# A change to a kernel

A Trainium2 kernel in raw Bass. Each change is traced through the code before it is run; then its result is given, and at the end why.

## The inputs

From the reference program:

~~~python
kernel_name = 'mk_vit_tower_cls_d1_tok_img768_r4_e5889c'
~~~

The reference program's inputs, by name, type and shape:

~~~text
x: float32 [32, 3, 128, 128]
cls_tok: float32 [1, 1, 192]
L0_tok_W_proj: float32 [192, 768]
L0_tok_b_proj: float32 [192]
L0_attn_W_Q: float32 [12, 192, 64]
L0_attn_b_Q: float32 [12, 64]
L0_attn_W_K: float32 [12, 192, 64]
L0_attn_b_K: float32 [12, 64]
L0_attn_W_V: float32 [12, 192, 64]
L0_attn_b_V: float32 [12, 64]
L0_attn_W_O: float32 [12, 64, 192]
L0_attn_b_O: float32 [192]
L0_ffn_gate_weight: float32 [8, 192]
L0_ffn_gate_bias: float32 [8]
L0_ffn_w1: float32 [8, 128, 192]
L0_ffn_w2: float32 [8, 192, 128]
L0_ffn_w3: float32 [8, 128, 192]
L0_ffn_sw1: float32 [128, 192]
L0_ffn_sw2: float32 [192, 128]
L0_ffn_sw3: float32 [128, 192]
~~~

## The kernel

This version passes the check below. Parts that the changes do not touch are left out, as marked.

~~~python
from contextlib import ExitStack
import concourse.bass as bass
from concourse import mybir
F32 = mybir.dt.float32
F32R = mybir.dt.float32r
ALU = mybir.AluOpType
ACT = mybir.ActivationFunctionType
AX_X = mybir.AxisListType.X
P = 128
HUGE = 3.0e38
IGNORE = -100000.0
LN_EPS = 1e-05
SUM_EPS = 1e-06
class Signal:
    def __init__(self, sem, per_group, before=0):
        self.sem, self.per_group, self.before = sem, per_group, before
    def at(self, g, n):
        return g * self.per_group + (self.before + n)
def vit_tower(nc, xt, w_proj, w_qkv, w_o, w_gate, w_ffn, w_2, b_proj, b_q, b_k, b_v, b_o,
              gate_bias, cls_tok, out):
    NG, _, KC, TG = xt.shape
    D = w_proj.shape[2]
    DR = D - P
    HP = w_o.shape[1]
    DH = 64
    HD = HP * P
    NE = w_2.shape[1]
    NR = NE - 1
    NQ = DH
    NK = NQ + 1
    IMG = TG // NQ
    NT = TG // P
    SC = 2 * NK
    NH2 = HP // 2
    VR = 64
# ... lines 36 to 38 left out
    with ExitStack() as ctx:
        def sb(name, shape, dt=F32):
            return ctx.enter_context(nc.sbuf_tensor(name, shape, dt))
        def sem(name):
            return ctx.enter_context(nc.semaphore(name))
        bank = [ctx.enter_context(nc.psum_tensor(f"bank{i}", [P, 512], F32)) for i in range(8)]
# ... lines 45 to 47 left out
        wproj = sb("wproj", [P, KC, D])
        wo = sb("wo", [P, HP, D])
        w2 = sb("w2", [P, NE, D])
        NW = w_qkv.shape[1]
        qkv_a = sb("qkv_a", [P, 2, NW], F32R)
        qkv_d = sb("qkv_d", [P, 2, NW], F32R)
        NF = w_ffn.shape[1]
        ffn_a = sb("ffn_a", [P, 2, NF], F32R)
        ffn_d = sb("ffn_d", [P, 2, NF], F32R)
        gate_a = sb("gate_a", [P, 2, NR], F32R)
        gate_d = sb("gate_d", [P, 2, NR], F32R)
        gate_raw = sb("gate_raw", [P, 2, NR])
# ... lines 60 to 63 left out
        bo = sb("bo", [1, D])
        gbias = sb("gbias", [P, NR])
        ones = sb("ones", [P, 2])
        power = sb("power", [P, NT])
        eps = sb("eps", [P, NT])
        ones_row = sb("ones_row", [1, P])
        const_row = sb("const_row", [1, VR])
        vw = sb("vw", [VR, D])
        earlier = sb("earlier", [P, NR, NR])
        xg = sb("xg", [P, KC, TG])
        h0 = sb("h0", [P, NT, D])
        h1 = sb("h1", [P, NT, D])
# ... lines 76 to 85 left out
        pn = sb("pn", [P, 2, 2 * HP, NQ])
# ... lines 87 to 89 left out
        silu = sb("silu", [P, 2, TG])
        hid = sb("hid", [P, NE, TG])
        stats1 = sb("stats1", [P, NT, 6])
        mv1 = sb("mv1", [P, NT, 2])
        stats2 = sb("stats2", [P, NT, 6])
        mv2 = sb("mv2", [P, NT, 2])
        g_lg = sb("g_lg", [P, NT, 2 * NR])
        g_sc = sb("g_sc", [P, NT, NR])
# ... lines 98 to 103 left out
        cw = sb("cw", [P, NT, 40])
        cwt = sb("cwt", [40, TG], F32R)
        c_row = sb("c_row", [1, D])
        c_h1 = sb("c_h1", [1, D])
        c_xn = sb("c_xn", [1, 2 * P])
        c_stats = sb("c_stats", [1, 6])
        c_mv = sb("c_mv", [1, 2])
        c_a_hi = sb("c_a_hi", [P, 2], F32R)
# ... lines 112 to 124 stand in the diff
        consts = sem("consts")
        waited = sem("waited")
        pool_step = sem("pool_step")
        w_hi, w_lo = sem("w_hi"), sem("w_lo")
        f_hi, f_lo = sem("f_hi"), sem("f_lo")
        c_pe, c_act, c_dve, c_pool = sem("c_pe"), sem("c_act"), sem("c_dve"), sem("c_pool")
        tok_done = Signal(sem("tok_done"), NT)
        h0_done = Signal(sem("h0_done"), NT)
        ln1 = Signal(sem("ln1"), 2 * NT)
        rstd1 = Signal(sem("rstd1"), 1)
        xn1 = Signal(sem("xn1"), NT)
        x1_turned = Signal(sem("x1_turned"), 2)
        x1_hi = Signal(sem("x1_hi"), 2)
        x1_lo = Signal(sem("x1_lo"), 2)
# ... lines 139 to 149 left out
        p_kept = Signal(sem("p_kept"), 2 * NT)
# ... lines 151 to 155 left out
        rstd2 = Signal(sem("rstd2"), 1)
        xn2 = Signal(sem("xn2"), NT)
# ... lines 158 to 161 left out
        NGS = 23
        gate_step = Signal(sem("gate_step"), NGS)
# ... lines 164 to 167 left out
        f1_done = Signal(sem("f1_done"), NE)
        f3_done = Signal(sem("f3_done"), NE)
        silu_done = Signal(sem("silu_done"), NE)
        w_spread = Signal(sem("w_spread"), NR)
        f_prod = Signal(sem("f_prod"), NE)
        f_hid = Signal(sem("f_hid"), NR)
# ... lines 174 to 176 left out
        A_, D_ = slice(0, P), slice(P, D)
        EARLY = 3
        def expert(c):
            return NR if c == 0 else c - 1
# ... lines 181 to 186 stand in the diff
        def qkv_place(n):
            if n < 2 * HP:
# ... lines 189 to 191 left out
        block = ctx.enter_context(nc.Block())
        @block.sync
# ... lines 194 to 220 stand in the diff
            sp.dma_start(w2[:], w_2).then_inc(d_w2, 16)
            sp.wait_ge(tok_done.sem, tok_done.at(0, NT))
            sp.dma_start(xg[:], xt[1]).then_inc(x_loaded, 16)
            def store_group(g):
                sp.wait_ge(y_kept.sem, y_kept.at(g, 2))
                for i in range(2):
                    dst = out[bass.ds(g * IMG, IMG), 1:1 + NQ, :].rearrange(
                        "(t i) q n -> i q t n", i=2)[i]
                    sp.dma_start(dst, h1[i * NQ:(i + 1) * NQ, :, :]).then_inc(stored, 16)
            with sp.Fori(0, NG - 2) as g:
                sp.wait_ge(tok_done.sem, tok_done.at(g + 1, NT))
                sp.dma_start(xg[:], xt[bass.ds(g + 2, 1)].rearrange("a p c t -> (a p) c t")
                             ).then_inc(x_loaded, 16)
# ... lines 234 to 240 stand in the diff
        @block.gpsimd
        def _(pool):
            steps = [0]
            def step(ins, at=None):
                ins.then_inc(pool_step, 1)
                steps[0] += 1
                pool.wait_ge(pool_step, steps[0] if at is None else at)
            nc.gpsimd.memset(ones[:], 1.0)
# ... lines 249 to 257 left out
            step(nc.gpsimd.memset(ident[:], 0.0))
            step(nc.gpsimd.affine_select(out=ident[:], in_=ident[:], compare_op=ALU.not_equal, fill=1.0,
                                         base=0, pattern=[[-1, P]], channel_multiplier=1))
            nc.gpsimd.memset(const_row[:, CB:CB + 1], 1.0)
            step(nc.gpsimd.memset(pcls[:, :, :, CB:CB + 1].rearrange("p a b c -> p (a b) c"), 1.0))
            for h in range(2):
                m = causal[h * NQ:(h + 1) * NQ, 0:NQ]
# ... lines 265 to 271 stand in the diff
                                         pattern=[[-1, NR], [0, P]], channel_multiplier=1))
# ... lines 273 to 298 stand in the diff
                for t in range(NT):
                    b = t % 2
                    pool.wait_ge(s_sum.sem, s_sum.at(g, 2 * t + 2))
                    if t >= 2:
                        pool.wait_ge(p_turned.sem, p_turned.at(g, 2 * (t - 2) + 2))
                    pr = s[:, b, :].rearrange("p (n c) -> p n c", c=NK)
                    r = rsum[:, b, :]
                    nc.gpsimd.tensor_tensor(pn[:, b], pr[:, :, 0:NQ],
                                            r.unsqueeze(2).to_broadcast([P, 2 * HP, NQ]), ALU.mult)
                    nc.gpsimd.tensor_tensor(
                        pcls[:, b, :, 0:HP].rearrange("p i j -> p j i"),
                        pr[:, :, NQ].rearrange("p (j i) -> p j i", i=2),
                        r.rearrange("p (j i) -> p j i", i=2), ALU.mult).then_inc(p_done.sem, 1)
            ahead = steps[0]
            def rstd2_of(g, at):
                pool.wait_ge(ln2.sem, ln2.at(g, 2 * NT))
                rstd(mv2[:, :, 1], rstd2.sem, at)
            with pool.Fori(0, NG - 1) as g:
                group(g)
# ... lines 318 to 337 stand in the diff
                    a = pe.transpose(to_a[:, t * P:(t + 1) * P], xn[:, t, 0:P], ident[:])
                    if t == NT - 1:
                        a.then_inc(turned.sem, 1)
                    d = pe.transpose(to_d[:, t * P:(t + 1) * P], xn[:, t, P:2 * P], ident[:])
                d.then_inc(turned.sem, 1)
            def qkv(g, chunks):
                for n in chunks:
                    if n == 0:
                        pe.wait_ge(x1_hi.sem, x1_hi.at(g, 2))
                        pe.wait_ge(x1_lo.sem, x1_lo.at(g, 2))
                    dst, before = qkv_place(n)
                    if before is not None:
                        pe.wait_ge(qkv_kept.sem, qkv_kept.at(g, before + 1))
                    if n < 2 * HP:
                        parts = split_products(xa_hi[:], xa_lo[:], xd[:], qkv_a, qkv_d,
                                               slice(n * P, (n + 1) * P))
                        for i, (x, w) in enumerate(parts):
                            mm = pe.matmul(dst[:], w, x, start=(i == 0), stop=(i == 4))
# ... lines 356 to 398 left out
            def values(g, t):
# ... lines 400 to 402 left out
                for j in range(HP):
                    if j % NH2 == 0:
                        wait_apart(pe, p_kept.sem, p_kept.at(g, 2 * t + j // NH2 + 1))
                    for h in range(2):
                        for i in range(2):
# ... lines 408 to 411 left out
                            if j == HP - 1 and h == 1:
                                mm.then_inc(z_done.sem, 1)
# ... lines 414 to 419 left out
            def gate(g):
                pe.wait_ge(x2_hi.sem, x2_hi.at(g, 2))
                pe.wait_ge(x2_lo.sem, x2_lo.at(g, 2))
                for t in range(NT):
                    tok = slice(t * P, (t + 1) * P)
                    dst = bank[2][:, t * 2 * NR:(t + 1) * 2 * NR]
                    for i, (x, w) in enumerate(((xa_hi, gate_a), (xa_lo, gate_a), (xd, gate_d))):
                        mm = pe.matmul(dst, x[:, tok], w[:].rearrange("p a e -> p (a e)"),
                                       start=(i == 0), stop=(i == 2))
# ... lines 429 to 436 stand in the diff
                    if c >= 2 and n == 1:
                        pe.wait_ge(f_prod.sem, f_prod.at(g, c - 1))
                    c0 = (2 * e + n) * P
                    parts = split_products(xa_hi[:], xa_lo[:], xd[:], ffn_a, ffn_d, slice(c0, c0 + P))
                    for i, (x, w) in enumerate(parts):
                        mm = pe.matmul(bank[4 + 2 * n + c % 2][:], w, x, start=(i == 0), stop=(i == 4))
                    mm.then_inc(done.sem, 1)
# ... lines 444 to 449 left out
                pe.matmul(bank[c % 2][:], onehot[:, expert(c), :], cwt[:], start=True, stop=True
                          ).then_inc(w_spread.sem, 1)
# ... lines 452 to 457 stand in the diff
                            mm = pe.matmul(bank[3][0:40, t * P:(t + 1) * P], cw[:, t, :], ident[:],
                                           start=True, stop=True)
                        mm.then_inc(cw_turned.sem, 1)
                    if c == EARLY:
                        spread_weight(g, 1)
                        spread_weight(g, 2)
                    if c > EARLY:
                        spread_weight(g, c - EARLY + 2)
                for c in range(NE - EARLY + 2, NE):
                    spread_weight(g, c)
            def down(g):
                order = [expert(c) for c in range(NE)]
                for t in range(NT):
                    dst = bank[2 + t // 2][:, (t % 2) * D:(t % 2 + 1) * D]
                    for n, e in enumerate(order):
# ... lines 473 to 476 left out
                        mm = pe.matmul(dst, hid[:, e, t * P:(t + 1) * P], w2[:, e, :],
                                       start=(n == 0), stop=(n == NE - 1))
                    if t % 2 == 1:
                        mm.then_inc(y_done.sem, 1)
            def last(g):
                return isinstance(g, int) and g == NG - 1
            def gate_base(g, n):
                return gate_step.at(g, n) + (NGS if last(g) else 0)
            def class_columns(n):
# ... lines 486 to 525 stand in the diff
                values(g, 0)
                turn_p(g, 1)
                scores(g, 3)
                project(g, 0)
                values(g, 1)
                turn_p(g, 2)
                project(g, 1)
                values(g, 2)
# ... lines 534 to 540 stand in the diff
                return range(2 * HP + 2 * t, 2 * HP + 2 * t + 2)
            with pe.Fori(0, NG - 1) as g:
                attention(g)
                embed(g + 1, [1])
                turn(g, xn2, x2_turned, bank[0], bank[1])
                embed(g + 1, [2])
                pe.wait_ge(f_lo, 8)
                gate(g)
                embed(g + 1, [3])
                experts(g)
                pe.wait_ge(silu_done.sem, silu_done.at(g, NE))
                turn(g + 1, xn1, x1_turned, bank[4], bank[5])
                pe.wait_ge(d_w2, 16)
# ... lines 554 to 579 stand in the diff
        def _(act):
            def split_hi(g, turned, hi, from_a, from_d):
                act.wait_ge(turned.sem, turned.at(g, 1))
                nc.scalar.copy(xa_hi[:], from_a[:]).then_inc(hi.sem, 1)
                act.wait_ge(turned.sem, turned.at(g, 2))
                nc.scalar.copy(xd[:], from_d[:]).then_inc(hi.sem, 1)
            def keep_qkv(g, chunks):
                for n in chunks:
                    act.wait_ge(qkv_done.sem, qkv_done.at(g, n + 1))
                    src = qkv_place(n)[0]
                    if n < HP:
                        ins = nc.scalar.activation(q[:, n].rearrange("p t c -> p (t c)"), src[:], ACT.Identity,
                                                   bias=bq[:, n:n + 1])
                    elif n < 2 * HP:
                        ins = nc.scalar.activation(k[:, n - HP, :, 0:NQ],
                                                   src[:].rearrange("p (m c) -> p m c", c=NQ), ACT.Identity,
                                                   bias=bk[:, n - HP:n - HP + 1])
                    else:
                        t, half = divmod(n - 2 * HP, 2)
                        ins = nc.scalar.copy(v[:, t, half * (HD // 2):(half + 1) * (HD // 2)],
                                             src[:, 0:HD // 2])
                    ins.then_inc(qkv_kept.sem, 1)
            def exp(g, t):
                act.wait_ge(s_shifted.sem, s_shifted.at(g, t + 1))
                nc.scalar.activation(s[:, t % 2, :], s[:, t % 2, :], ACT.Exp).then_inc(s_exp.sem, 1)
            def keep_p(g, t):
                for half in range(2):
# ... lines 607 to 609 left out
                    nc.scalar.copy(pt[:, t % 2, half * NH2:(half + 1) * NH2, :].rearrange("p j c -> p (j c)"),
                                   bank[4 + half][:, 0:NH2 * P]).then_inc(p_kept.sem, 1)
            def keep_z(g, t):
                for i in range(2):
                    act.wait_ge(z_done.sem, z_done.at(g, 2 * t + i + 1))
                    nc.scalar.copy(q[:, :, t, i * NQ:(i + 1) * NQ],
                                   bank[6 + i][:, 0:HP * NQ].rearrange("p (j c) -> p j c", c=NQ)
# ... lines 617 to 623 stand in the diff
                keep_qkv(g, range(v0 + 4, v0 + 6))
                keep_p(g, 0)
                keep_qkv(g, range(v0 + 6, NQKV))
                exp(g, 2)
                keep_z(g, 0)
                keep_p(g, 1)
                exp(g, 3)
                keep_z(g, 1)
                keep_p(g, 2)
                keep_z(g, 2)
                keep_p(g, 3)
                keep_z(g, 3)
# ... lines 636 to 641 stand in the diff
                        act.wait_ge(f_prod.sem, f_prod.at(g, c - 1))
                    nc.scalar.activation(silu[:, c % 2, :], bank[4 + c % 2][:], ACT.Silu
                                         ).then_inc(silu_done.sem, 1)
                    if c == EARLY - 1:
                        act.wait_ge(cw_turned.sem, cw_turned.at(g, 1))
                        nc.scalar.copy(cwt[:], bank[3][0:40, :]).then_inc(cw_hi.sem, 1)
            def last(g):
# ... lines 649 to 665 stand in the diff
                split_hi(g, x2_turned, x2_hi, bank[0], bank[1])
                experts(g)
# ... lines 668 to 683 stand in the diff
            def split_lo(g, hi, lo, from_a, from_d):
                dve.wait_ge(hi.sem, hi.at(g, 1))
                nc.vector.tensor_tensor(xa_lo[:], from_a[:], xa_hi[:].bitcast(F32), ALU.subtract
                                        ).then_inc(lo.sem, 1)
                dve.wait_ge(hi.sem, hi.at(g, 2))
                nc.vector.tensor_tensor(xd[DR:P, :], from_d[DR:P, :], xd[DR:P, :].bitcast(F32),
                                        ALU.subtract).then_inc(lo.sem, 1)
            def keep_h0(g, tiles):
                for t in tiles:
                    dve.wait_ge(tok_done.sem, tok_done.at(g, t + 1))
                    nc.vector.tensor_tensor(h0[:, t, :], bank[4 + t][:, 0:D], bproj[:], ALU.add
                                            ).then_inc(h0_done.sem, 1)
                for t in tiles:
                    dve.wait_ge(h0_done.sem, h0_done.at(g, t + 1))
                    nc.vector.bn_stats(stats1[:, t, :], h0[:, t, :]).then_inc(ln1.sem, 1)
# ... lines 699 to 707 left out
            def aggregate(g, stats, mv, ln):
                wait_apart(dve, ln.sem, ln.at(g, NT))
                for t in range(NT):
                    nc.vector.bn_aggr(mv[:, t, :], stats[:, t, :]).then_inc(ln.sem, 1)
            def normalise(g, tiles, h, mv, rstd, normal):
                if tiles[0] == 0:
                    dve.wait_ge(rstd.sem, rstd.at(g, 1))
                for t in tiles:
                    m, r = mv[:, t, 0:1], mv[:, t, 1:2]
                    nc.vector.tensor_scalar(xn[:, t, 0:P], h[:, t, 0:P], m, r, ALU.subtract, ALU.mult)
                    nc.vector.tensor_scalar(
                        xn[:, t, P:2 * P].rearrange("p (a b) -> p a b", a=2),
                        h[:, t, P:D].unsqueeze(1).to_broadcast([P, 2, DR]), m, r,
                        ALU.subtract, ALU.mult).then_inc(normal.sem, 1)
# ... lines 722 to 758 left out
            def route(np, nt, logits, exp_done, at, between={}):
# ... lines 760 to 762 left out
                def step(ins):
                    ins.then_inc(gate_step.sem, 1)
                    done[0] += 1
                    if done[0] in between:
                        between[done[0]]()
                    dve.wait_ge(gate_step.sem, at(done[0]))
# ... lines 769 to 801 left out
                nc.vector.reciprocal(tot, tot).then_inc(gate_step.sem, 1)
                done[0] += 1
                return done[0], ss, tot
            def weights(np, nt, ss, tot):
                for c in (0, 32):
                    ins = nc.vector.tensor_tensor(cw[0:np, 0:nt, c:c + NR], ss,
                                                  tot.unsqueeze(2).to_broadcast([np, nt, NR]), ALU.mult)
                return ins
            def last(g):
                return isinstance(g, int) and g == NG - 1
            def gate_base(g, n):
                return gate_step.at(g, n) + (NGS if last(g) else 0)
# ... lines 814 to 820 stand in the diff
                    lambda: dve.wait_ge(g_exp.sem, g_exp.at(g, 1)), lambda n: gate_base(g, n), between)
# ... lines 822 to 827 stand in the diff
                nc.vector.tensor_tensor(cwt[32:40, :], bank[3][32:40, :], cwt[32:40, :].bitcast(F32),
                                        ALU.subtract).then_inc(cw_lo.sem, 1)
            def product(g, c):
                dve.wait_ge(silu_done.sem, silu_done.at(g, c + 1))
                dve.wait_ge(f3_done.sem, f3_done.at(g, c + 1))
                nc.vector.tensor_tensor(hid[:, expert(c), :], bank[6 + c % 2][:], silu[:, c % 2, :], ALU.mult
                                        ).then_inc(f_prod.sem, 1)
            def weigh(g, c):
# ... lines 836 to 838 left out
                nc.vector.tensor_tensor(h, bank[c % 2][:], h, ALU.mult).then_inc(f_hid.sem, 1)
            def experts(g):
                for c in range(2, NE):
                    product(g, c)
                    if c == EARLY - 1:
                        keep_weights(g)
                    if c == EARLY:
                        weigh(g, 1)
# ... lines 847 to 852 stand in the diff
                        if c in (4, 5, 6, 7):
                            normalise(g + 1, [c - 4], h0, mv1, rstd1, xn1)
                for c in range(NE - EARLY + 2, NE):
                    weigh(g, c)
            def keep_y(g):
                for half in range(2):
                    dve.wait_ge(y_done.sem, y_done.at(g, half + 1))
                    hh = h1[:, 2 * half:2 * half + 2, :]
                    nc.vector.tensor_tensor(hh, bank[2 + half][:, 0:2 * D].rearrange("p (t n) -> p t n", t=2),
                                            hh, ALU.add).then_inc(y_kept.sem, 1)
            nc.vector.memset(mv1[:], 0.0).then_inc(y_kept.sem, 2)
# ... lines 864 to 904 stand in the diff
                attention(g)
                normalise(g, range(NT), h1, mv2, rstd2, xn2)
                keep_h0(g + 1, [0, 1])
                split_lo(g, x2_hi, x2_lo, bank[0], bank[1])
                gating(g)
                experts(g)
# ... lines 911 to 937 stand in the diff
def kernel(x, cls_tok, L0_tok_W_proj, L0_tok_b_proj, L0_attn_W_Q, L0_attn_b_Q, L0_attn_W_K, L0_attn_b_K,
           L0_attn_W_V, L0_attn_b_V, L0_attn_W_O, L0_attn_b_O, L0_ffn_gate_weight, L0_ffn_gate_bias,
# ... lines 940 to 944 left out
    B, C, H, W = x.shape
    p, groups = 16, 4
    D = L0_tok_W_proj.shape[0]
    nh, _, dh = L0_attn_W_Q.shape
    n = (H // p) * (W // p)
    xt = x.reshape(B, C, H // p, p, W // p, p).transpose(1, 3, 5, 0, 2, 4).reshape(-1, 128, groups, B * n // groups)
    xt = xt.transpose(2, 1, 0, 3)
    def chunks(w):
# ... lines 953 to 959 left out
    w_ffn = np.stack([w1, w3], 1).transpose(3, 0, 1, 2).reshape(D, -1)
# ... lines 961 to 984 left out
~~~

## The check

Each version is built for the chip and then run in the instruction-level simulator with its race detector on. The run must end, and the outputs must be finite and agree with the reference within bounds. A version can fail by a data race, a semaphore race, a deadlock, NaN or inf, wrong values, a read of memory that it has not written, or a refusal by the build. The simulator fills memory that was never written with NaN and refuses most reads of bytes that still belong to an earlier tile. The race detector takes semaphore waits and drains, with what follows from them, as order. Queue order serves between TensorE's matmuls and transposes, except in the row-tile case below; on another engine it does not order a compute instruction's write after an earlier compute instruction's read, whatever the distance. It also counts as data races, when nothing orders them, two engines on one PSUM bank and 32-partition quadrant, reads included; two matmuls from different row tiles of one tiling mode into one bank and quadrant; and two Pool instructions in which different Q7 cores both read or both write the same 16 partitions, the cores being counted from each operand's start partition. A wait on an engine's compute instruction covers its earlier compute instructions. Most reads of SBUF or PSUM bytes last written under another tensor's name are refused, padding included.

## Change 1, to the kernel above

~~~diff
--- before.py
+++ after.py
@@ -112,13 +112,17 @@
         c_a_lo = sb("c_a_lo", [P, 2], F32R)
         c_d = sb("c_d", [P, 2], F32R)
         vblk = silu[:].rearrange("p a t -> p (a t)")[:, 0:HP * VR].rearrange("p (j c) -> p j c", j=HP)
+        c_kv = pn[0:1].rearrange("p b n c -> p (b n c)")
+        c_raw = xg[:, 0, 0:4 * NE]
+        c_silu = sb("c_silu", [P, NE])
         c_hid = sb("c_hid", [P, NE])
         c_cw = sb("c_cw", [P, NR])
         c_out = sb("c_out", [1, D])
         WT = NW // 3
         stage = hid[:].rearrange("p e t -> p (e t)").rearrange("p (n b c) -> p n b c", n=3, b=2)
-        d_cls, d_small, d_proj, d_wo, d_w2, d_gate = (sem(n) for n in (
-            "d_cls", "d_small", "d_proj", "d_wo", "d_w2", "d_gate"))
+        d_cls, d_small, d_wo, d_w2, d_gate = (sem(n) for n in (
+            "d_cls", "d_small", "d_wo", "d_w2", "d_gate"))
+        d_first = [sem(f"d_first{i}") for i in range(KC // 2)]
         d_raw = [sem(f"d_raw{i}") for i in range(3)]
         x_loaded = sem("x_loaded")
         stored = sem("stored")
@@ -181,6 +185,9 @@
         def split_products(a_hi, a_lo, d, w_a, w_d, cols):
             return [(a_hi, w_a[:, 0, cols]), (a_hi, w_a[:, 1, cols]), (a_lo, w_a[:, 0, cols]),
                     (d, w_d[:, 0, cols]), (d, w_d[:, 1, cols])]
+        def qkv_third(i):
+            n = (i + 1) % 3
+            return slice(n * WT, (n + 1) * WT)
         def wait_apart(eng, semaphore, value):
             eng.wait_ge(semaphore, value)
             eng.sem_inc(waited, 1)
@@ -194,27 +201,28 @@
         def _(sp):
             def rows(t):
                 return t.rearrange("(a n) -> a n", a=1)
+            def thirds(i, w, c):
+                sp.dma_start(stage[:, i, 0, :], w[A_, c]).then_inc(d_raw[i], 16)
+                sp.dma_start(stage[0:DR, i, 1, :], w[D_, c]).then_inc(d_raw[i], 16)
+                sp.dma_start(stage[DR:P, i, 1, :], w[D_, c]).then_inc(d_raw[i], 16)
             sp.dma_start(c_row[:], cls_tok).then_inc(d_cls, 16)
+            for i, loaded in enumerate(d_first):
+                c = slice(2 * i, 2 * i + 2)
+                sp.dma_start(wproj[:, c, :], w_proj[:, c, :]).then_inc(loaded, 16)
+                sp.dma_start(xg[:, c, :], xt[0][:, c, :]).then_inc(loaded, 16)
+            thirds(0, w_qkv, qkv_third(0))
             small = [(bproj[:], rows(b_proj).to_broadcast([P, D])),
                      (gbias[:], rows(gate_bias).to_broadcast([P, NR])),
                      (bo[:], rows(b_o)), (bq[:], b_q), (bk[:], b_k), (bv[:], b_v)]
             for dst, src in small:
                 sp.dma_start(dst, src).then_inc(d_small, 16)
-            sp.dma_start(wproj[:], w_proj).then_inc(d_proj, 16)
-            sp.dma_start(xg[:], xt[0]).then_inc(x_loaded, 16)
-            for i in range(3):
-                c = slice(i * WT, (i + 1) * WT)
-                sp.dma_start(stage[:, i, 0, :], w_qkv[A_, c]).then_inc(d_raw[i], 16)
-                sp.dma_start(stage[0:DR, i, 1, :], w_qkv[D_, c]).then_inc(d_raw[i], 16)
-                sp.dma_start(stage[DR:P, i, 1, :], w_qkv[D_, c]).then_inc(d_raw[i], 16)
+            for i in (1, 2):
+                thirds(i, w_qkv, qkv_third(i))
             sp.dma_start(wo[:], w_o).then_inc(d_wo, 16)
             for i in range(3):
-                c = slice(i * WT, (i + 1) * WT)
                 sp.wait_ge(w_hi, 2 * (i + 1))
                 sp.wait_ge(w_lo, 2 * (i + 1))
-                sp.dma_start(stage[:, i, 0, :], w_ffn[A_, c]).then_inc(d_raw[i], 16)
-                sp.dma_start(stage[0:DR, i, 1, :], w_ffn[D_, c]).then_inc(d_raw[i], 16)
-                sp.dma_start(stage[DR:P, i, 1, :], w_ffn[D_, c]).then_inc(d_raw[i], 16)
+                thirds(i, w_ffn, slice(i * WT, (i + 1) * WT))
             sp.dma_start(gate_raw[:, 0, :], w_gate[A_, :]).then_inc(d_gate, 16)
             sp.dma_start(gate_raw[0:DR, 1, :], w_gate[D_, :]).then_inc(d_gate, 16)
             sp.dma_start(gate_raw[DR:P, 1, :], w_gate[D_, :]).then_inc(d_gate, 16)
@@ -234,7 +242,7 @@
                 store_group(g)
             for g in range(NG - 2, NG):
                 store_group(g)
-            sp.wait_ge(c_dve, 15)
+            sp.wait_ge(c_dve, 16)
             sp.dma_start(out[:, 0, :].rearrange("(a b) n -> a b n", a=1),
                          c_out[:].unsqueeze(1).to_broadcast([1, NG * IMG, D])).then_inc(stored, 16)
             sp.wait_ge(stored, 32 + NG * 32 + 16)
@@ -265,7 +273,14 @@
                 step(nc.gpsimd.affine_select(out=m, in_=m, compare_op=ALU.is_ge, fill=IGNORE,
                                              base=0, pattern=[[-1, NQ]], channel_multiplier=1))
             nc.gpsimd.affine_select(out=earlier[:], in_=earlier[:], compare_op=ALU.is_ge, fill=0.0,
-                                    base=-1, pattern=[[1, NR], [-1, NR]], channel_multiplier=0)
+                                    base=-1, pattern=[[1, NR], [-1, NR]], channel_multiplier=0
+                                    ).then_inc(consts, 1)
+            def rstd(var, done, at=None):
+                step(nc.gpsimd.tensor_tensor(var, var, eps[0:var.shape[0], 0:var.shape[1]], ALU.add), at)
+                nc.gpsimd.tensor_tensor(var, var, power[0:var.shape[0], 0:var.shape[1]], ALU.pow
+                                        ).then_inc(done, 1)
+            pool.wait_ge(c_dve, 2)
+            rstd(c_mv[:, 1:2], c_pool)
             oh = s[0:40].rearrange("p a b -> p (a b)")[:, 0:NR * P].rearrange("p (e n) -> p e n", e=NR)
             step(nc.gpsimd.memset(oh, 0.0))
             step(nc.gpsimd.affine_select(out=oh, in_=oh, compare_op=ALU.not_equal, fill=1.0, base=0,
@@ -273,26 +288,17 @@
             step(nc.gpsimd.affine_select(out=oh, in_=oh, compare_op=ALU.not_equal, fill=1.0, base=-32,
                                          pattern=[[-1, NR], [0, P]], channel_multiplier=1))
             nc.gpsimd.tensor_copy(onehot[:], oh).then_inc(consts, 1)
-            def rstd(var, done, at=None):
-                step(nc.gpsimd.tensor_tensor(var, var, eps[0:var.shape[0], 0:var.shape[1]], ALU.add), at)
-                nc.gpsimd.tensor_tensor(var, var, power[0:var.shape[0], 0:var.shape[1]], ALU.pow
-                                        ).then_inc(done, 1)
-            pool.wait_ge(c_dve, 2)
-            rstd(c_mv[:, 1:2], c_pool)
             pool.wait_ge(ln1.sem, ln1.at(0, 2 * NT))
             rstd(mv1[:, :, 1], rstd1.sem)
             for i in range(3):
                 c = slice(i * WT, (i + 1) * WT)
-                pool.wait_ge(d_raw[i], 96)
                 for n, w in enumerate((ffn_a, ffn_d)):
-                    nc.gpsimd.tensor_copy(w[:, 0, c], stage[:, i, n, :]).then_inc(f_hi, 1)
                     pool.wait_ge(f_hi, 2 * i + n + 1)
                     nc.gpsimd.tensor_tensor(w[:, 1, c], stage[:, i, n, :], w[:, 0, c].bitcast(F32),
                                             ALU.subtract).then_inc(f_lo, 1)
             pool.wait_ge(d_gate, 48)
             for n, w in enumerate((gate_a, gate_d)):
-                nc.gpsimd.tensor_copy(w[:, 0, :], gate_raw[:, n, :]).then_inc(f_hi, 1)
-                pool.wait_ge(f_hi, 7 + n)
+                step(nc.gpsimd.tensor_copy(w[:, 0, :], gate_raw[:, n, :]))
                 nc.gpsimd.tensor_tensor(w[:, 1, :], gate_raw[:, n, :], w[:, 0, :].bitcast(F32),
                                         ALU.subtract).then_inc(f_lo, 1)
             def group(g):
@@ -318,20 +324,29 @@
                 rstd2_of(g, g * 2 + (ahead + 1))
                 pool.wait_ge(ln1.sem, ln1.at(g + 1, 2 * NT))
                 rstd(mv1[:, :, 1], rstd1.sem, g * 2 + (ahead + 2))
-            group(NG - 1)
             pool.wait_ge(c_dve, 9)
             rstd(c_mv[:, 1:2], c_pool, 2 * (NG - 1) + ahead + 1)
+            group(NG - 1)
             rstd2_of(NG - 1, 2 * (NG - 1) + ahead + 2)
         @block.tensor
         def _(pe):
             def embed(g, tiles):
                 if tiles[0] == 0:
-                    pe.wait_ge(x_loaded, (g + 1) * 16)
+                    pe.wait_ge(x_loaded, g * 16)
                 for t in tiles:
                     for c in range(KC):
                         mm = pe.matmul(bank[4 + t][:, 0:D], xg[:, c, t * P:(t + 1) * P], wproj[:, c, :],
                                        start=(c == 0), stop=(c == KC - 1))
                     mm.then_inc(tok_done.sem, 1)
+            def embed_first():
+                for c in range(KC):
+                    if c % 2 == 0:
+                        pe.wait_ge(d_first[c // 2], 32)
+                    for t in range(NT):
+                        mm = pe.matmul(bank[4 + t][:, 0:D], xg[:, c, t * P:(t + 1) * P], wproj[:, c, :],
+                                       start=(c == 0), stop=(c == KC - 1))
+                        if c == KC - 1:
+                            mm.then_inc(tok_done.sem, 1)
             def turn(g, normal, turned, to_a, to_d):
                 for t in range(NT):
                     pe.wait_ge(normal.sem, normal.at(g, t + 1))
@@ -429,8 +444,10 @@
                 mm.then_inc(gate_done.sem, 1)
             def hidden(g, c):
                 e = expert(c)
-                if c == 0:
-                    pe.wait_ge(h0_done.sem, h0_done.at(g + 1, NT) if not last(g) else h0_done.at(NG - 1, NT))
+                if c == 0 and not last(g):
+                    pe.wait_ge(h0_done.sem, h0_done.at(g + 1, NT))
+                if c == 1 and last(g):
+                    pe.wait_ge(c_dve, 13)
                 for n, done in ((0, f1_done), (1, f3_done)):
                     if c >= 2 and n == 0:
                         pe.wait_ge(silu_done.sem, silu_done.at(g, c - 1))
@@ -452,6 +469,8 @@
             def experts(g):
                 for c in range(NE):
                     hidden(g, c)
+                    if c == EARLY - 1 and last(g):
+                        class_output()
                     if c == EARLY - 1:
                         pe.wait_ge(gate_step.sem, gate_base(g, NGS))
                         for t in range(NT):
@@ -486,40 +505,85 @@
                 pe.matmul(bank[n][:, 0:2], c_xn[:, 0:P], ones[0:1, :], start=True, stop=True)
                 pe.matmul(bank[n][:, 2:4], c_xn[:, P:2 * P], ones[0:1, :], start=True, stop=True
                           ).then_inc(c_pe, 1)
-            def class_products(dst, w_a, w_d, first, count):
-                for n in range(count):
-                    parts = split_products(c_a_hi[:], c_a_lo[:], c_d[:], w_a, w_d,
-                                           slice((first + n) * P, (first + n + 1) * P))
+            def class_rows():
+                for n, b in enumerate((0, 1, 3)):
+                    c0 = HD + n * 512
+                    parts = split_products(c_a_hi[:, 0:1], c_a_lo[:, 0:1], c_d[:, 0:1], qkv_a, qkv_d,
+                                           slice(c0, c0 + 512))
                     for i, (x, w) in enumerate(parts):
-                        mm = pe.matmul(dst[:, 2 * n:2 * n + 2], w, x, start=(i == 0), stop=(i == 4))
+                        mm = pe.matmul(bank[b][0:1, :], x, w, start=(i == 0), stop=(i == 4))
                 return mm
+            def class_gate():
+                for i, (x, w) in enumerate(((c_a_hi, gate_a), (c_a_lo, gate_a), (c_d, gate_d))):
+                    mm = pe.matmul(bank[4][0:1, 256:256 + 2 * NR], x[:, 0:1],
+                                   w[:].rearrange("p a e -> p (a e)"), start=(i == 0), stop=(i == 2))
+                mm.then_inc(c_pe, 1)
+            def class_hidden(chunks):
+                for n in chunks:
+                    parts = split_products(c_a_hi[:], c_a_lo[:], c_d[:], ffn_a, ffn_d,
+                                           slice(n * P, (n + 1) * P))
+                    for i, (x, w) in enumerate(parts):
+                        mm = pe.matmul(bank[5][:, 2 * n:2 * n + 2], w, x, start=(i == 0), stop=(i == 4))
+                if n == 2 * NE - 1:
+                    mm.then_inc(c_pe, 1)
+            def class_output():
+                pe.wait_ge(c_dve, 15)
+                for e in range(NE):
+                    mm = pe.matmul(bank[2][0:1, 256:256 + D], c_hid[:, e:e + 1], w2[:, e, :],
+                                   start=(e == 0), stop=(e == NE - 1))
+                mm.then_inc(c_pe, 1)
             pe.wait_ge(consts, 1)
-            pe.wait_ge(d_proj, 16)
-            embed(0, range(NT))
-            turn(0, xn1, x1_turned, bank[2], bank[3])
             pe.wait_ge(c_dve, 3)
             class_columns(0)
+            embed_first()
             pe.wait_ge(c_act, 2)
             pe.wait_ge(c_dve, 4)
-            pe.wait_ge(w_hi, 6)
-            pe.wait_ge(w_lo, 6)
-            class_products(bank[1], qkv_a, qkv_d, HP, 2 * HP).then_inc(c_pe, 1)
+            pe.wait_ge(w_hi, 4)
+            pe.wait_ge(w_lo, 4)
+            class_rows().then_inc(c_pe, 1)
+            turn(0, xn1, x1_turned, bank[2], bank[4])
+            pe.wait_ge(c_act, 3)
+            for n in range(2 * HP):
+                mm = pe.matmul(bank[5][:, 2 * n:2 * n + 2], c_kv[:, n * P:(n + 1) * P], ones[0:1, :],
+                               start=True, stop=True)
+            mm.then_inc(c_pe, 1)
             pe.wait_ge(d_wo, 16)
             pe.wait_ge(d_small, 96)
             pe.wait_ge(c_dve, 6)
             for j in range(HP):
-                pe.matmul(bank[6][0:VR, 0:D], vblk[:, j, :], wo[:, j, :], start=(j == 0), stop=False)
-            pe.matmul(bank[6][0:VR, 0:D], const_row[:], bo[:], start=False, stop=True).then_inc(c_pe, 1)
-            pe.wait_ge(c_act, 3)
-            pe.matmul(bank[7][0:1, 0:D], ones[0:VR, 0:1], vw[:], start=True, stop=True).then_inc(c_pe, 1)
-            pe.wait_ge(c_dve, 7)
+                pe.matmul(bank[5][0:VR, 256:256 + D], vblk[:, j, :], wo[:, j, :], start=(j == 0), stop=False)
+            pe.matmul(bank[5][0:VR, 256:256 + D], const_row[:], bo[:], start=False, stop=True
+                      ).then_inc(c_pe, 1)
+            pe.wait_ge(consts, 2)
+            pe.wait_ge(w_hi, 6)
+            pe.wait_ge(w_lo, 6)
             def attention(g):
-                qkv(g, range(2 * HP))
+                if last(g):
+                    pe.wait_ge(x1_lo.sem, x1_lo.at(g, 2))
+                    pe.matmul(bank[4][0:1, 0:D], ones[0:VR, 0:1], vw[:], start=True, stop=True
+                              ).then_inc(c_pe, 1)
+                    qkv(g, range(3))
+                    pe.wait_ge(c_dve, 10)
+                    class_columns(5)
+                    qkv(g, range(3, 6))
+                    pe.wait_ge(c_act, 6)
+                    pe.wait_ge(c_dve, 11)
+                    class_gate()
+                    qkv(g, range(6, 2 * HP))
+                else:
+                    qkv(g, range(2 * HP))
+                qkv(g, range(2 * HP, 2 * HP + 1))
                 scores(g, 0)
-                qkv(g, values_of(0))
+                qkv(g, range(2 * HP + 1, 2 * HP + 2))
+                if last(g):
+                    pe.wait_ge(gate_step.sem, gate_step.at(g, NGS))
+                    pe.matmul(bank[5][:, 0:NR], ones_row[:], cw[0:1, 0, 0:NR], start=True, stop=True
+                              ).then_inc(c_pe, 1)
                 scores(g, 1)
                 qkv(g, values_of(1))
                 qkv(g, values_of(2))
+                if last(g):
+                    pe.wait_ge(c_dve, 12)
                 turn_p(g, 0)
                 scores(g, 2)
                 qkv(g, values_of(3))
@@ -534,7 +598,10 @@
                 turn_p(g, 3)
                 project(g, 2)
                 values(g, 3)
-                if not last(g):
+                if last(g):
+                    pe.wait_ge(p_kept.sem, p_kept.at(g, 2 * NT))
+                    class_hidden(range(4))
+                else:
                     embed(g + 1, [0])
                 project(g, 3)
             def values_of(t):
@@ -554,26 +621,10 @@
                 down(g)
             g = NG - 1
             attention(g)
-            pe.wait_ge(c_dve, 10)
-            class_columns(4)
-            pe.wait_ge(c_act, 5)
-            pe.wait_ge(c_dve, 11)
-            for i, (x, w) in enumerate(((c_a_hi, gate_a), (c_a_lo, gate_a), (c_d, gate_d))):
-                mm = pe.matmul(bank[5][0:1, 0:2 * NR], x[:, 0:1],
-                               w[:].rearrange("p a e -> p (a e)"), start=(i == 0), stop=(i == 2))
-            mm.then_inc(c_pe, 1)
-            class_products(bank[6], ffn_a, ffn_d, 0, 2 * NE).then_inc(c_pe, 1)
+            class_hidden(range(4, 12))
             turn(g, xn2, x2_turned, bank[0], bank[1])
+            class_hidden(range(12, 2 * NE))
             gate(g)
-            pe.wait_ge(gate_step.sem, gate_step.at(g, NGS))
-            pe.matmul(bank[7][:, 0:NR], ones_row[:], cw[0:1, 0, 0:NR], start=True, stop=True
-                      ).then_inc(c_pe, 1)
-            pe.wait_ge(c_dve, 14)
-            for e in range(NE):
-                mm = pe.matmul(bank[7][0:1, 256:256 + D], c_hid[:, e:e + 1], w2[:, e, :],
-                               start=(e == 0), stop=(e == NE - 1))
-            mm.then_inc(c_pe, 1)
-            pe.wait_ge(c_dve, 15)
             experts(g)
             down(g)
         @block.scalar
@@ -617,7 +668,16 @@
                                    ).then_inc(z_kept.sem, 1)
             def attention(g):
                 v0 = 2 * HP
-                keep_qkv(g, range(v0 + 2))
+                if last(g):
+                    keep_qkv(g, range(3))
+                    class_hi(5, 6)
+                    keep_qkv(g, range(3, 9))
+                    act.wait_ge(gate_step.sem, gate_step.at(g, 2))
+                    nc.scalar.activation(g_sc[0:1, 0, :], g_sc[0:1, 0, :], ACT.Exp, scale=-1.0
+                                         ).then_inc(c_act, 1)
+                    keep_qkv(g, range(9, v0 + 2))
+                else:
+                    keep_qkv(g, range(v0 + 2))
                 exp(g, 0)
                 keep_qkv(g, range(v0 + 2, v0 + 4))
                 exp(g, 1)
@@ -636,6 +696,10 @@
             def experts(g):
                 act.wait_ge(gate_step.sem, gate_base(g, 2))
                 nc.scalar.activation(g_sc[:], g_sc[:], ACT.Exp, scale=-1.0).then_inc(g_exp.sem, 1)
+                if last(g):
+                    act.wait_ge(c_dve, 13)
+                    nc.scalar.activation(c_silu[:], c_raw.rearrange("p (e n) -> p e n", n=4)[:, :, 0],
+                                         ACT.Silu).then_inc(c_act, 1)
                 for c in range(NE):
                     act.wait_ge(f1_done.sem, f1_done.at(g, c + 1))
                     if c >= 2:
@@ -649,17 +713,30 @@
                 return isinstance(g, int) and g == NG - 1
             def gate_base(g, n):
                 return gate_step.at(g, n) + (NGS if last(g) else 0)
+            def class_hi(b, c_pe_step):
+                act.wait_ge(c_pe, c_pe_step)
+                nc.scalar.copy(c_a_hi[:], bank[b][:, 0:2]).then_inc(c_act, 1)
+                nc.scalar.copy(c_d[:], bank[b][:, 2:4]).then_inc(c_act, 1)
+            def expert_weights_hi(i):
+                act.wait_ge(d_raw[i], 96)
+                c = slice(i * WT, (i + 1) * WT)
+                for n, w in enumerate((ffn_a, ffn_d)):
+                    nc.scalar.copy(w[:, 0, c], stage[:, i, n, :]).then_inc(f_hi, 1)
+            class_hi(0, 1)
             for i in range(3):
-                c = slice(i * WT, (i + 1) * WT)
                 act.wait_ge(d_raw[i], 48)
                 for n, w in enumerate((qkv_a, qkv_d)):
-                    nc.scalar.copy(w[:, 0, c], stage[:, i, n, :]).then_inc(w_hi, 1)
-            split_hi(0, x1_turned, x1_hi, bank[2], bank[3])
-            act.wait_ge(c_pe, 1)
-            nc.scalar.copy(c_a_hi[:], bank[0][:, 0:2]).then_inc(c_act, 1)
-            nc.scalar.copy(c_d[:], bank[0][:, 2:4]).then_inc(c_act, 1)
-            act.wait_ge(c_pe, 3)
-            nc.scalar.copy(vw[:], bank[6][0:VR, 0:D]).then_inc(c_act, 1)
+                    nc.scalar.copy(w[:, 0, qkv_third(i)], stage[:, i, n, :]).then_inc(w_hi, 1)
+            expert_weights_hi(0)
+            act.wait_ge(c_pe, 2)
+            for n, b in enumerate((0, 1, 3)):
+                ins = nc.scalar.copy(c_kv[:, n * 512:(n + 1) * 512], bank[b][0:1, :])
+            ins.then_inc(c_act, 1)
+            expert_weights_hi(1)
+            split_hi(0, x1_turned, x1_hi, bank[2], bank[4])
+            act.wait_ge(c_pe, 4)
+            nc.scalar.copy(vw[:], bank[5][0:VR, 256:256 + D]).then_inc(c_act, 1)
+            expert_weights_hi(2)
             act.wait_ge(d_small, 96)
             with act.Fori(0, NG - 1) as g:
                 attention(g)
@@ -668,16 +745,7 @@
                 split_hi(g + 1, x1_turned, x1_hi, bank[4], bank[5])
             g = NG - 1
             attention(g)
-            act.wait_ge(c_pe, 5)
-            nc.scalar.copy(c_a_hi[:], bank[4][:, 0:2]).then_inc(c_act, 1)
-            nc.scalar.copy(c_d[:], bank[4][:, 2:4]).then_inc(c_act, 1)
-            act.wait_ge(gate_step.sem, gate_step.at(g, 2))
-            nc.scalar.activation(g_sc[0:1, 0, :], g_sc[0:1, 0, :], ACT.Exp, scale=-1.0).then_inc(c_act, 1)
             split_hi(g, x2_turned, x2_hi, bank[0], bank[1])
-            act.wait_ge(c_pe, 7)
-            nc.scalar.activation(silu[:, 0, 0:NE],
-                                 bank[6][:, 0:4 * NE].rearrange("p (e n) -> p e n", n=4)[:, :, 0],
-                                 ACT.Silu).then_inc(c_act, 1)
             experts(g)
         @block.vector
         def _(dve):
@@ -814,7 +882,10 @@
             def gating(g):
                 dve.wait_ge(gate_done.sem, gate_done.at(g, 1))
                 between = {13: lambda: product(g, 0), 20: lambda: product(g, 1)}
-                if not last(g):
+                if last(g):
+                    between[12] = class_hid
+                    between[14] = class_weigh
+                else:
                     between[2] = lambda: keep_h0(g + 1, [2, 3])
                 n, ss, tot = route(
                     P, NT, bank[2][:, 0:2 * NR * NT].rearrange("p (t c) -> p t c", t=NT),
@@ -822,6 +893,13 @@
                 assert n + 1 == NGS, n
                 dve.wait_ge(gate_step.sem, gate_base(g, n))
                 weights(P, NT, ss, tot).then_inc(gate_step.sem, 1)
+            def class_hid():
+                dve.wait_ge(c_act, 8)
+                nc.vector.tensor_tensor(c_hid[:], c_raw.rearrange("p (e n) -> p e n", n=4)[:, :, 2],
+                                        c_silu[:], ALU.mult).then_inc(c_dve, 1)
+            def class_weigh():
+                dve.wait_ge(c_dve, 14)
+                nc.vector.tensor_tensor(c_hid[:, 0:NR], c_hid[:, 0:NR], c_cw[:], ALU.mult).then_inc(c_dve, 1)
             def keep_weights(g):
                 dve.wait_ge(cw_turned.sem, cw_turned.at(g, 1))
                 dve.wait_ge(cw_hi.sem, cw_hi.at(g, 1))
@@ -847,6 +925,10 @@
                         weigh(g, 2)
                     if c > EARLY:
                         weigh(g, c - EARLY + 2)
+                    if c == 4 and last(g):
+                        dve.wait_ge(c_pe, 10)
+                        nc.vector.tensor_tensor(c_out[:], bank[2][0:1, 256:256 + D], c_h1[:], ALU.add
+                                                ).then_inc(c_dve, 1)
                     if not last(g):
                         if c == 3:
                             aggregate(g + 1, stats1, mv1, ln1)
@@ -864,41 +946,45 @@
             nc.vector.memset(mv2[:], 0.0).then_inc(stored, 32)
             dve.wait_ge(d_cls, 16)
             class_norm(c_row, 0)
-            dve.wait_ge(d_small, 96)
-            keep_h0(0, range(NT))
-            aggregate(0, stats1, mv1, ln1)
-            normalise(0, range(NT), h0, mv1, rstd1, xn1)
-            for i in range(3):
-                c = slice(i * WT, (i + 1) * WT)
-                for n, w in enumerate((qkv_a, qkv_d)):
-                    dve.wait_ge(w_hi, 2 * i + n + 1)
-                    nc.vector.tensor_tensor(w[:, 1, c], stage[:, i, n, :], w[:, 0, c].bitcast(F32),
-                                            ALU.subtract).then_inc(w_lo, 1)
-            split_lo(0, x1_hi, x1_lo, bank[2], bank[3])
             def class_lo(b, act_step):
                 dve.wait_ge(c_act, act_step)
                 nc.vector.tensor_tensor(c_a_lo[:], bank[b][:, 0:2], c_a_hi[:].bitcast(F32), ALU.subtract)
                 nc.vector.tensor_tensor(c_d[DR:P, :], bank[b][DR:P, 2:4], c_d[DR:P, :].bitcast(F32),
                                         ALU.subtract).then_inc(c_dve, 1)
+            def weights_lo(i):
+                c = qkv_third(i)
+                for n, w in enumerate((qkv_a, qkv_d)):
+                    dve.wait_ge(w_hi, 2 * i + n + 1)
+                    nc.vector.tensor_tensor(w[:, 1, c], stage[:, i, n, :], w[:, 0, c].bitcast(F32),
+                                            ALU.subtract).then_inc(w_lo, 1)
             class_lo(0, 2)
-            dve.wait_ge(c_pe, 2)
-            kv = bank[1][:, 0:4 * HP].rearrange("p (j n) -> p j n", n=2)[:, :, 0]
+            weights_lo(0)
+            weights_lo(1)
+            dve.wait_ge(d_small, 96)
+            keep_h0(0, range(NT))
+            aggregate(0, stats1, mv1, ln1)
+            weights_lo(2)
+            normalise(0, range(NT), h0, mv1, rstd1, xn1)
+            split_lo(0, x1_hi, x1_lo, bank[2], bank[4])
+            dve.wait_ge(c_pe, 3)
+            kv = bank[5][:, 0:4 * HP].rearrange("p (j n) -> p j n", n=2)[:, :, 0]
             nc.vector.tensor_tensor(k[:, :, :, NQ], kv[:, 0:HP].unsqueeze(2).to_broadcast([P, HP, IMG]),
                                     bk[:].unsqueeze(2).to_broadcast([P, HP, IMG]), ALU.add
                                     ).then_inc(c_dve, 1)
+            flat = vblk.rearrange("p j c -> p (j c)")
             dve.wait_ge(consts, 1)
-            flat = vblk.rearrange("p j c -> p (j c)")
             for h in range(2):
                 hs = slice(h * DH, (h + 1) * DH)
                 nc.vector.tensor_copy(flat[hs, 32 * h:32 * h + (HP - 1) * (VR + 1) + 1:VR + 1],
                                       kv[hs, HP:2 * HP])
             nc.vector.tensor_copy(vblk[:, :, CB], bv[:]).then_inc(c_dve, 1)
-            dve.wait_ge(c_pe, 4)
-            nc.vector.tensor_tensor(c_h1[:], bank[7][0:1, 0:D], c_row[:], ALU.add).then_inc(c_dve, 1)
             def attention(g):
                 for t in range(NT):
                     masked_scores(g, t)
                     sums(g, t)
+                    if t == 0 and last(g):
+                        dve.wait_ge(c_pe, 8)
+                        nc.vector.tensor_copy(c_cw[:], bank[5][:, 0:NR]).then_inc(c_dve, 1)
                 keep_h1(g)
                 aggregate(g, stats2, mv2, ln2)
             with dve.Fori(0, NG - 1) as g:
@@ -911,27 +997,21 @@
                 split_lo(g + 1, x1_hi, x1_lo, bank[4], bank[5])
                 keep_y(g)
             g = NG - 1
-            attention(g)
+            dve.wait_ge(c_pe, 5)
+            nc.vector.tensor_tensor(c_h1[:], bank[4][0:1, 0:D], c_row[:], ALU.add).then_inc(c_dve, 1)
             dve.wait_ge(c_dve, 7)
             class_norm(c_h1, 7)
-            normalise(g, range(NT), h1, mv2, rstd2, xn2)
-            class_lo(4, 5)
-            dve.wait_ge(c_pe, 6)
-            n, ss, tot = route(1, 1, bank[5][0:1, 0:2 * NR].rearrange("p (t c) -> p t c", t=1),
-                               lambda: dve.wait_ge(c_act, 6), lambda n: gate_step.at(g, n))
+            class_lo(5, 6)
+            dve.wait_ge(c_pe, 7)
+            n, ss, tot = route(1, 1, bank[4][0:1, 256:256 + 2 * NR].rearrange("p (t c) -> p t c", t=1),
+                               lambda: dve.wait_ge(c_act, 7), lambda n: gate_step.at(g, n))
             dve.wait_ge(gate_step.sem, gate_step.at(g, n))
             weights(1, 1, ss, tot).then_inc(gate_step.sem, 1)
+            attention(g)
+            normalise(g, range(NT), h1, mv2, rstd2, xn2)
             split_lo(g, x2_hi, x2_lo, bank[0], bank[1])
-            dve.wait_ge(c_pe, 8)
-            nc.vector.tensor_copy(c_cw[:], bank[7][:, 0:NR]).then_inc(c_dve, 1)
-            dve.wait_ge(c_act, 7)
-            nc.vector.tensor_tensor(c_hid[:],
-                                    bank[6][:, 0:4 * NE].rearrange("p (e n) -> p e n", n=4)[:, :, 2],
-                                    silu[:, 0, 0:NE], ALU.mult).then_inc(c_dve, 1)
-            dve.wait_ge(c_dve, 13)
-            nc.vector.tensor_tensor(c_hid[:, 0:NR], c_hid[:, 0:NR], c_cw[:], ALU.mult).then_inc(c_dve, 1)
             dve.wait_ge(c_pe, 9)
-            nc.vector.tensor_tensor(c_out[:], bank[7][0:1, 256:256 + D], c_h1[:], ALU.add).then_inc(c_dve, 1)
+            nc.vector.tensor_copy(c_raw, bank[5][:, 0:4 * NE]).then_inc(c_dve, 1)
             gating(g)
             experts(g)
             keep_y(g)
~~~

### Trace

1. The diff in order.
- Names: `c_kv` is a view of `pn`, `c_raw` a view of `xg`; `c_silu` is new; `d_first[0..2]` replace `d_proj`.
- SP: weights and first tokens load in pairs of chunks; the qkv thirds load in the order K, V, Q; the final `c_dve` wait is 16.
- Pool: `consts` is now raised twice, the class rstd is earlier, and the ffn high copies leave Pool.
- PE: `embed_first`, `class_rows` (banks 0, 1, 3), kv turning (bank 5), and the last group's class work spread over attention and experts (banks 4, 5, 2).
- ACT: `class_hi`, `expert_weights_hi`, a `c_kv` copy and `c_silu`.
- DVE: `weights_lo`, `class_hid`, `class_weigh`, a `c_raw` copy, and the class route before the last attention.

2. Shapes. `class_rows` spans columns HD to HD+1536, and K plus V is 2·HD, so HD=768, HP=6. NW=2304 and WT=768. `cwt` has 40 rows, so NR=8, NE=9, NF=2304. `c_kv` has 2·12·64=1536 columns, an exact fit. KC=768/128=6, so three pairs. `c_raw` has 36 columns; bank 5 gets 18 chunks of 2 = 36. Each class row is 512 fp32 = 2 KiB, one bank.

3. First loads. Each `d_first[i]` takes two DMAs, and PE waits for the full 32. `xt[1]` is the first to raise `x_loaded`, and `embed(g)` waits for `g * 16`: g=1 gives 16, g=2 gives 32. The load of `xt[1]` waits for `tok_done` NT, raised on each tile's c=5 matmul. The four open groups of `embed_first` sit in four different banks. Closed.

4. Third order. `qkv_third(0)` is 768..1536 (K), then V, then Q. `class_rows` needs K and V and waits for `w_hi` 4, `w_lo` 4. The Q third is covered by the waits for 6 before attention. SP reuses `stage[i]` after both counts reach 2(i+1). ACT waits `d_raw[i]` 96, raises `f_hi`, and Pool follows through `f_hi`, so its removed DMA wait is implied. Six `f_lo` plus two for the gate make 8, which PE still awaits before `hid` can be overwritten.

5. Can the start lock? DVE reaches `c_dve` 3 with `c_row` and Pool's rstd. Pool raises `consts` 1 before waiting for `c_dve` 2. PE does `class_columns(0)` (c_pe 1), ACT makes c_act 2, DVE c_dve 4, then `w_lo` 2 and 4. ACT copies all three thirds before `expert_weights_hi(0)`, whose DMA needs only `w_hi` 2, `w_lo` 2. `c_kv` needs c_pe 2, `expert_weights_hi(1)` needs `w_lo` 4, and the third needs `w_lo` 6, given after tokens are embedded. No cycle.

6. Counters. c_pe: columns 1, rows 2, kv 3, vblk·wo 4, vw 5, columns 6, gate 7, broadcast 8, hidden 9, output 10. c_act: 2 by the first `class_hi`, `c_kv` 3, vw 4, second `class_hi` 6, Exp 7, Silu 8. c_dve: norm 3, lo 4, k 5, vblk 6, h1 7, norm 10, lo 11, `c_cw` 12, `c_raw` 13, `c_hid` 14, weighted 15, `c_out` 16. Every printed wait matches. Pool gains two gate steps before `ahead` is taken; loop waits are ahead+1 and +2, then the class rstd and rstd2 take the same two places after the loop.

7. `consts` 1 no longer covers `oh`, which lives in `s`. Could DVE overwrite `s` while Pool reads it? PE waits for `consts` 2 before any scores, and DVE's score work follows PE's result. Closed. `earlier` itself carries count 1.

8. Banks at the start. `turn` writes banks 2 and 4 after `xn1`; `keep_h0` precedes that on DVE, so bank 4 is free. Rows in 0, 1, 3 are read by ACT before c_act 3. Bank 5 kv is read by DVE before c_dve 6, and only then does PE write columns 256..448. The vw read of bank 5 is after ACT's `split_hi`, so x1_hi does not cover it. Does PE write bank 5 before that read ends? `turn_p` is behind `qkv_kept`, which ACT raises after vw. The bank list of `qkv_place` is left out. In the printed last attention, banks 4 and 5 hold class values between q/k chunks, and in earlier trips they hold the turned x1, so nothing printed puts an early chunk there.

9. PE's `ones` product reads vw in the last group only, after `x1_lo.at(g, 2)`. That follows ACT's x1_hi of group NG-1, issued after the vw copy. PE also then owns bank 4. `c_kv` in `pn` is read by PE before any scores, hence before Pool's first `pn` write.

10. Last attention. PE does chunks 0..2, then waits c_dve 10. DVE gets there by c_pe 5 and Pool's rstd, and Pool waits for c_dve 9 before `group(NG - 1)`. ACT keeps 0..2, then takes c_pe 6; PE waits c_act 6, c_dve 11. ACT keeps 3..8 and waits for gate step 2, whose source c_pe 7 is already issued. The route ends before DVE's attention; PE waits NGS and writes bank 5, DVE copies `c_cw` (12), and PE waits 12 before `turn_p(0)` writes banks 4 and 5. `sums(g, 0)` needs exp(0), which needs chunk 13, issued before the broadcast. No cycle.

11. One chunk of V now precedes `scores(g, 0)` as before, because `values_of(0)` was chunks 12 and 13. Correction: the old order was scores first, then both; chunk 12 has moved ahead. Its bank and wait are in left-out lines. Done and kept counts stay in order; the bank overlap with scores is not visible.

12. Hidden units. `class_hidden(range(4))` waits for all `p_kept`, so ACT has left bank 5. Each pair is a closed group, so a later start clearing bits does no harm. DVE's `c_raw` copy follows c_pe 9, which also covers PE's `xg` reads. `hidden(1)` writes banks 5 and 7 after c_dve 13. `hidden(0)` lost its wait, yet writes 4 and 6, whose readers precede x2_hi and xn2.

13. `c_silu` waits 13, and `class_hid` waits c_act 8, which carries both `c_raw` and `c_cw` back to DVE. `class_weigh` waits 14. PE's `class_output` writes bank 2 after 15, at route step 14. The logits in bank 2 would have to be read after step 14 to collide; the route body is left out, but `g_sc` is already ready for ACT at step 2. DVE reads the output at c=4; `hidden(8)` waits for f_prod 7, raised by product(6), so `down` follows that read. DVE's c=4 wait needs only c_dve 15: no lock.

14. Operands. Class rows use a one-column F32R stationary, the form the gate already had; copies start at partition 0, and no Pool instruction touches PSUM. `c_silu` adds 36 bytes of payload per partition.

15. Weighing: no printed line yields a fault. The riskiest access is PE's bank 5 reuse against ACT's late vw read, closed by `qkv_kept` before `turn_p`; what remains is the unseen bank placement around chunk 12 and the scores. The forecast is a pass.

Verdict before the run: it passes the check (chance of passing: 77 in 100).

### Result

The version passed the check.

## Why change 1 passed

A near version failed with a data race:

~~~text
PsumBankConflict: PSUM bank conflict (core 0): PE WRITE(bank5) and the earlier DVE READ(bank5) both use PSUM bank 5, partitions 0-31, and nothing orders them: the earlier instruction is DVE instruction #458 and engine PE is only synchronized with DVE instructions through #457.
Prior Instruction I-2825 : DVE TensorCopy wait:S[c_pe]>=8 out=[dt.float32@c_cw_set:[[8, 128], [1, 8]]] in=[dt.float32@bank5_set:[[512, 128], [1, 8]]]  update:S[c_dve]++1
[cut]
~~~

From that version to this one:

~~~diff
--- before.py
+++ after.py
@@ -583,4 +583,6 @@
                 qkv(g, values_of(1))
                 qkv(g, values_of(2))
+                if last(g):
+                    pe.wait_ge(c_dve, 12)
                 turn_p(g, 0)
                 scores(g, 2)
~~~

The place most easily broken is bank 5 in the last group's attention. PE broadcasts the class routing weights with `pe.matmul(bank[5][:, 0:NR], ones_row[:], cw[0:1, 0, 0:NR]`. DVE then reads them with `nc.vector.tensor_copy(c_cw[:], bank[5][:, 0:NR])` and raises `c_dve` to 12. Shortly after, `turn_p(g, 0)` refills banks 4 and 5, the banks from which `keep_p` copies (`bank[4 + half]`).

In this version `pe.wait_ge(c_dve, 12)` under `if last(g)` stands directly before that `turn_p`, so the read has ended. The near version differs only by lacking those two lines. Its message names DVE instruction #458, a TensorCopy from bank 5 into `c_cw` behind `c_pe` 8, against a PE write of bank 5, with PE synchronized only through #457. That last one is likely the end of `sums(g, 0)`, which DVE issues directly before the copy: Pool waits for it through `s_sum` and raises `p_done`, on which `turn_p` presumably waits. The PE instruction is cut from the message; it is likely the first bank 5 write of `turn_p`, whose body is left out.

The deciding rule is that two engines may not use one PSUM bank and 32-partition quadrant without an order, reads included. The message applies it, and the Trainium skill's page on PSUM states it for the chip.

The trace in hindsight. Step 10 decided it: "PE waits 12 before `turn_p(0)` writes banks 4 and 5" is the exact protection the near version lacks.

Step 11 says one V chunk precedes `scores(g, 0)` "as before"; formerly none did, as the step itself then corrects. Step 13 says the c=4 wait "needs only c_dve 15". That wait is on `c_pe` 10, and `class_output` also stands behind `hidden(2)`, which needs `silu_done` 1 and `f_prod` 1. Both are given earlier, so no lock follows.

Steps 8 and 15 close the vw read through `qkv_kept`, which rests on the left-out `qkv_place` and `turn_p`. Steps 11 and 13 left open chunk 12's bank and the logits read in the left-out route body. The pass settles these doubts for the checker.

To carry over. When a small result is threaded through a PSUM bank between steps of an attention pipeline, find the other engine's read of it and check that the bank's next matmul or transpose is behind a wait that covers that read, such as one on the read itself or on a later compute instruction of that engine, since a wait on that engine's preceding instruction does not cover it.
